# Cross-attention, then a top-2 mixture of experts with a shared expert

A Trainium2 kernel in raw Bass, and a series of changes to it. Each change is traced through the code, then its result is given.

The kernel runs one layer over 16 tiles of 128 tokens: cross-attention onto 77 keys with 16 heads and a residual sum, then a gated feed-forward with eight routed experts and one shared expert. The tensor engine multiplies into eight PSUM banks, the scalar engine does exponentials, activations and copies, the vector engine does statistics, sums and the low halves of split operands, and the pool engine does masks, scales, weight splits and indirect transfers. Tokens are scattered into per-expert lists in DRAM; 55 items follow, 9 shared tiles, 39 expert tiles and 7 more shared tiles, in a loop that runs `gate_up` two items ahead of `down`. At the end the expert rows come back into `sum_tiles`, are added to `resid`, and are stored to `out`. All order across engines comes from counted semaphores, and buffers such as `x2_t`, `w_hi` and the PSUM banks are reused for later phases.

## The inputs

The reference program's inputs, by name, type and shape:

~~~text
x: float32 [2, 1024, 256]
ctx_1024: float32 [2, 77, 256]
L0_xattn_w_q: float32 [256, 256]
L0_xattn_w_k: float32 [256, 256]
L0_xattn_w_v: float32 [256, 256]
L0_xattn_w_o: float32 [256, 256]
L0_ffn_gate_w: float32 [8, 256]
L0_ffn_w1: float32 [8, 256, 256]
L0_ffn_w2: float32 [8, 256, 256]
L0_ffn_w3: float32 [8, 256, 256]
L0_ffn_sw1: float32 [256, 256]
L0_ffn_sw2: float32 [256, 256]
L0_ffn_sw3: float32 [256, 256]
L0_ffn_expert_bias: float32 [8]
~~~

## The kernel

This version passes the check below. Parts that the changes do not touch are left out, as marked.

~~~python
import numpy as np
import concourse.bass as bass
from concourse import mybir
F32 = mybir.dt.float32
F32R = mybir.dt.float32r
BF16 = mybir.dt.bfloat16
I32 = mybir.dt.int32
U32 = mybir.dt.uint32
ALU = mybir.AluOpType
ACT = mybir.ActivationFunctionType
AXX = mybir.AxisListType.X
P = 128
BATCH, SEQ, DIM = 2, 1024, 256
KEYS, HEADS = 77, 16
HD = DIM // HEADS
TOKENS = BATCH * SEQ
TILES = TOKENS // P
TILES_PER_BATCH = SEQ // P
KT = DIM // P
EXPERTS, TOPK = 8, 2
EPS = 1e-5
BANK = 512
HEADS_PER_BANK = 4
BANK_COLS = HEADS_PER_BANK * KEYS
HALF_COLS = HEADS * KEYS // 2
CHUNKS = -(-HEADS * KEYS // P)
WHOLE_CHUNKS, CHUNK_REST = divmod(HEADS * KEYS, P)
PCOLS = CHUNKS * P
VHEADS = 3
VN = CHUNKS * VHEADS
VW = VHEADS * HD
HV = HD + 1
VALUE_SPLIT = 8
SPLIT_FROM, SPLIT_PARTS = 2, (3, 3, 3, 3, 3, 3, 3, 2, 2, 2)
SCATTERS = {10: (0,), 11: (1,), 12: (2, 3), 14: (4, 5), 15: (6, 7)}
SHARED_SPLIT = {12: (0, 1), 14: (2, 3)}
SPLIT_BESIDE = {2: 6, 3: 7, 4: 8, 13: 9, 17: 10, 21: 11, 25: 12, 48: 13, 49: 14, 50: 15}
HOME = (2, 3, 0, 1, 4, 5, 2, 3, 4, 5, 2, 3, 4, 5, 2, 3)
UP = 2 * DIM
EW = KT * UP + KT * DIM
REGION = TOKENS + P
EXPERT, SCORE, ID_EVEN, ID_ODD = DIM, DIM + 2, DIM + 4, DIM + 5
ROW = DIM + 6
ROW_BUFS = 8
LIST_BUFS = 4
RESULTS = TOPK * TOKENS
TILES_B = TOPK * TOKENS // P + EXPERTS - 1
PART = 512
PARTS = (EXPERTS + 1) * EW // PART
PART_ORDER = tuple(range(EXPERTS * EW // PART, PARTS)) + tuple(range(EXPERTS * EW // PART))
SHARED_PARTS = EW // PART
STAGES = 4
PIECE = 256
GROUPS = ((0, 4), (4, 4), (8, 2), (10, 2), (12, 2), (14, 2))
PROJECTED = (8, 12, 14, 15, 16, 16)
EARLY = 9
ITEMS = TILES + TILES_B
LAST_EXPERT = EARLY + TILES_B - 1
POOL_SUMS = 4
SUM_GROUPS = ((0, 2), (2, 2), (4, 2), (6, 2), (8, 1), (9, 2), (11, 2), (13, 2), (15, 1))
LOGIT_COL, COUNT_COL = DIM, DIM + 32
RANK_COL, PEAK_COL = DIM, DIM
TABLE_LINKS = 13
WARM_UP = 7
TURNED_BANK = (0, 2, 3)
def head_base(c):
    return min(P * c // KEYS, HEADS - VHEADS)
def group_ending(t):
    for g, (first, n) in enumerate(GROUPS):
        if first + n - 1 == t:
            return g
    return None
CHOICE, MASKS, PLACES = 4, 5, 6
def group_of(t):
    return max(g for g, (first, _) in enumerate(GROUPS) if first <= t)
def shared_tile(n):
    if n < EARLY:
        return n
    return n - TILES_B if n > LAST_EXPERT else None
def item_of(t):
    return t if t < EARLY else t + TILES_B
def split_beside(n):
    return SPLIT_BESIDE.get(n)
def need(eng, semaphore, value):
    if value > 0:
        eng.wait_ge(semaphore, value)
def live(t):
    return 0 <= t < TILES
def parts_at(i):
    if not 0 <= i - SPLIT_FROM < len(SPLIT_PARTS):
        return []
    done = sum(SPLIT_PARTS[:i - SPLIT_FROM])
    return list(range(done, done + SPLIT_PARTS[i - SPLIT_FROM]))
def cols(n, width=DIM):
    return bass.ds(n * width, width)
def v3(t, a):
    return t.rearrange("p (a b) -> p a b", a=a)
def layer_kernel(nc, x, xt, ctxt, wqt, wkt, wvt, wot, gatet, bias, wffn, out):
    def sb(name, n, dt=F32):
        return nc.alloc_sbuf_tensor(name, [P, n], dt)
    lists = nc.dram_tensor("lists", [EXPERTS * REGION + P, ROW], F32, kind="Internal").ap()
    results = nc.dram_tensor("results", [RESULTS + 2 * P, DIM], F32, kind="Internal").ap()
    resid = sb("resid", TILES * DIM)
    value_rows = nc.dram_tensor("value_rows", [BATCH, HEADS * KEYS, HD], F32, kind="Internal").ap()
# ... lines 105 to 173 left out
    list_rows = probs[:, 0:LIST_BUFS * ROW]
    y_rows = probs_t[:, 0:2 * DIM]
    passed = probs_t[:, 2 * DIM:2 * DIM + TILES_B * EXPERTS]
    passed_n = probs_t[:, 2 * DIM + TILES_B * EXPERTS:2 * DIM + 2 * TILES_B * EXPERTS]
    sum_tiles = w_hi[:, 0:TILES * TOPK * DIM].bitcast(F32).rearrange("p (t w) -> p t w", t=TILES)
    psum = nc.alloc_psum_tensor("psum", [P, 8 * BANK], F32)
    bank = [psum[:, n * BANK:(n + 1) * BANK] for n in range(8)]
    o_b, q_b, a_b, r_b = bank[4:8]
    hidden_b, ht_b, y_b = (bank[1], bank[0]), bank[3], bank[2]
    score_view = (psum[:, 0:4 * BANK].rearrange("p (g c) -> p g c", g=4)[:, :, 0:BANK_COLS]
                  .rearrange("p g (h k) -> p g h k", k=KEYS))
    s = {name: nc.alloc_semaphore(name) for name in (
        "x0_in x1_in x2_in x3_in xt0_in xt1_in xt2_in xt3_in ctx_in wk_in wq_in wv_in wo_in gate_in bias_in "
        "w_in0 w_in1 w_in2 w_in3 split_hi split_lo "
        "filled masked pads_done k_ps k_high k_low k_masked head_rows v_ps v_out v_stored v_in0 v_in1 v_done "
        "mean_ps centred "
        "ln1_step rstd1_done q_ps q_high q_low s_ps maxed peak_ps peak_out shifted exped pt_ps pt_out "
        "pv_ps inv_done normed at_ps at_out o_ps x1_done ln2_step rstd2_done xn2_done "
        "t2_ps t2_out gate_ps tanh_g route_step rank_ps rank_read place_step dest_done "
        "scat0 scat1 scat2 scat3 scat4 scat5 scat6 scat7 counts_ps counted table_step pad_out "
        "x2_high x2_low b_in0 b_in1 b_in2 b_in3 b_t_ps b_x_high b_x_low b_h_ps b_silu b_hid b_ht_ps b_h_high b_h_low b_y_ps "
        "b_added b_y b_mine b_share b_meta b_out0 b_out1 "
        "c_in0 c_in1 c_in2 c_in3 c_in4 c_in5 c_in6 c_in7 c_in8 c_pool c_first c_sum c_out").split()}
    w_in, scat = [s[f"w_in{n}"] for n in range(STAGES)], [s[f"scat{n}"] for n in range(ROW_BUFS)]
    b_in, b_out = [s[f"b_in{n}"] for n in range(LIST_BUFS)], [s["b_out0"], s["b_out1"]]
    c_in = [s[f"c_in{n}"] for n in range(len(SUM_GROUPS))]
    links_of = [2 + 2 * n + 6 for _, n in GROUPS]
    links_before = [sum(links_of[:g]) for g in range(len(GROUPS))]
    with nc.Block() as block:
        @block.sync
        def _(sp):
            x_tiles = x.rearrange("(t p) d -> p t d", p=P)
            resid_tiles = resid[:, :].rearrange("p (t d) -> p t d", d=DIM)
            xt_tiles, turned = xt.rearrange("p (t d) -> p t d", d=DIM), v3(x_t[:, :], TILES)
            sp.dma_start(wk, wkt).then_inc(s["wk_in"], 16)
            sp.dma_start(turned[:, 0:1, :], xt_tiles[:, 0:1, :]).then_inc(s["xt0_in"], 16)
            sp.dma_start(resid_tiles[:, 0:1, :], x_tiles[:, 0:1, :]).then_inc(s["x0_in"], 16)
            sp.dma_start(turned[:, 1:3, :], xt_tiles[:, 1:3, :]).then_inc(s["xt1_in"], 16)
            sp.dma_start(resid_tiles[:, 1:3, :], x_tiles[:, 1:3, :]).then_inc(s["x1_in"], 16)
            sp.wait_ge(s["v_stored"], 16)
            sp.wait_ge(s["filled"], 17)
            for b in range(BATCH):
                to = v3(v_rows[b], CHUNKS)
                sp.dma_start(to[:, 0:WHOLE_CHUNKS, :], value_rows[b, 0:WHOLE_CHUNKS * P, :]
                             .rearrange("(c p) d -> p c d", p=P)).then_inc(s[f"v_in{b}"], 16)
                sp.dma_start(to[0:CHUNK_REST, WHOLE_CHUNKS, :],
                             value_rows[b, WHOLE_CHUNKS * P:, :]).then_inc(s[f"v_in{b}"], 16)
            sp.dma_start(turned[:, 3:9, :], xt_tiles[:, 3:9, :]).then_inc(s["xt2_in"], 16)
            sp.dma_start(wo[:, :], wot).then_inc(s["wo_in"], 16)
            sp.dma_start(resid_tiles[:, 3:9, :], x_tiles[:, 3:9, :]).then_inc(s["x2_in"], 16)
            for n, part in enumerate(PART_ORDER):
                if n == STAGES:
                    sp.dma_start(turned[:, 9:, :], xt_tiles[:, 9:, :]).then_inc(s["xt3_in"], 16)
                    sp.dma_start(resid_tiles[:, 9:, :], x_tiles[:, 9:, :]).then_inc(s["x3_in"], 16)
                need(sp, s["split_lo"], (n - STAGES + 1) * (PART // PIECE))
                sp.dma_start(w_stage[:, cols(n % STAGES, PART)],
                             wffn[:, cols(part, PART)]).then_inc(w_in[n % STAGES], 16)
            sp.wait_ge(s["pads_done"], 4)
            sp.dma_start(lists[EXPERTS * REGION:, :], pad_rows[:, :]).then_inc(s["pad_out"], 16)
            sp.wait_ge(s["counted"], 1)
            for e in range(EXPERTS):
                n_rows = sp.value_load(counts_i[0:1, e:e + 1])
                sp.dma_start(lists[bass.ds(n_rows + e * REGION, P), :], pad_rows[:, :]).then_inc(s["pad_out"], 16)
            sp.wait_ge(s["table_step"], TABLE_LINKS)
            sp.wait_ge(s["pad_out"], 16 * (EXPERTS + 1))
            for n in range(ROW_BUFS):
                sp.wait_ge(scat[n], 16 * TOPK * (TILES // ROW_BUFS))
            for j in range(TILES_B):
                row = sp.value_load(row_i[0:1, j:j + 1], min_val=0, max_val=EXPERTS * REGION)
                need(sp, s["b_t_ps"], j - LIST_BUFS + 1)
                need(sp, s["b_meta"], j - LIST_BUFS + 1)
                sp.dma_start(list_rows[:, cols(j % LIST_BUFS, ROW)],
                             lists[bass.ds(row, P), :]).then_inc(b_in[j % LIST_BUFS], 16)
            for par in range(2):
                sp.wait_ge(b_out[par], 16 * ((TILES_B + 1 - par) // 2))
            token_rows = results[0:RESULTS, :].rearrange("(t k) d -> t (k d)", k=TOPK)
            token_tiles = token_rows.rearrange("(t p) w -> p t w", p=P)
            for n, (t, tiles) in enumerate(SUM_GROUPS):
                sp.dma_start(sum_tiles[:, t:t + tiles, :], token_tiles[:, t:t + tiles, :]).then_inc(c_in[n], 16)
            out_tiles = out.rearrange("(t p) d -> p t d", p=P)
            for n, (t, tiles) in enumerate(SUM_GROUPS):
                sp.wait_ge(s["c_sum"], n + 1)
                sp.dma_start(out_tiles[:, t:t + tiles, :], resid_tiles[:, t:t + tiles, :]).then_inc(s["c_out"], 16)
            sp.wait_ge(s["c_out"], 16 * len(SUM_GROUPS))
        @block.gpsimd
        def _(pool):
            fills = ((ident, 0.0), (head_of, 1.0), (mean_of, 1.0 / DIM), (val_mask, 1.0), (upper, 1.0), (ones, 1.0),
                     (silu_table, 0.0), (ones_e, 1.0), (minus_half, -0.5), (row_max, 0.0), (v_rows0, 0.0), (act_s, 0.0))
            for t, value in fills:
                pool.memset(t[:, :], value).then_inc(s["filled"], 1)
            pool.memset(probs[:, HEADS * KEYS:PCOLS], 0.0).then_inc(s["filled"], 1)
            for t, pitch, n in ((iota_e, 1, EXPERTS), (iota_m, P, TILES), (iota_j, 1, TILES_B)):
                pool.iota(t[:, :], pattern=[[pitch, n]], base=0, channel_multiplier=0,
                          allow_small_or_imprecise_dtypes=True).then_inc(s["filled"], 1)
            pool.iota(ids[:, :], pattern=[[P * TOPK, TILES]], base=0, channel_multiplier=TOPK,
                      allow_small_or_imprecise_dtypes=True).then_inc(s["filled"], 1)
            pool.wait_ge(s["filled"], 17)
            def cut(t, op, fill, base, pattern, per_partition):
                pool.affine_select(out=t, in_=t, compare_op=op, fill=fill, base=base, pattern=[pattern],
                                   channel_multiplier=per_partition).then_inc(s["masked"], 1)
            cut(ident[:, :], ALU.not_equal, 1.0, 0, [-1, P], 1)
            cut(head_of[:, :], ALU.is_ge, 0.0, 0, [-HD, 2 * HEADS_PER_BANK], 1)
            pool.wait_ge(s["masked"], 2)
            cut(head_of[:, :], ALU.is_ge, 0.0, HD - 1, [HD, 2 * HEADS_PER_BANK], -1)
            pool.wait_ge(s["masked"], 3)
            pool.tensor_tensor(head_mask[:, :], head_of[:, 0:HEADS_PER_BANK], head_of[:, HEADS_PER_BANK:],
                               ALU.add).then_inc(s["masked"], 1)
            for c in range(CHUNKS):
                cut(val_mask[:, cols(c, VHEADS)], ALU.is_ge, 0.0, P * c - KEYS * head_base(c),
                    [-KEYS, VHEADS], 1)
            pool.wait_ge(s["masked"], 4 + CHUNKS)
            for c in range(CHUNKS):
                cut(val_mask[:, cols(c, VHEADS)], ALU.is_ge, 0.0, KEYS * head_base(c) + KEYS - 1 - P * c,
                    [KEYS, VHEADS], -1)
            cut(upper[:, :], ALU.is_ge, 0.0, -1, [1, P], -1)
            for a, b, value in ((0, ROW, 0.0), (EXPERT, EXPERT + TOPK, -1.0)):
                need(pool, s["pads_done"], 1 if a else 0)
                pool.memset(pad_rows[:, a:b], value).then_inc(s["pads_done"], 1)
            for a, extra in ((ID_EVEN, 0), (ID_ODD, P)):
                pool.iota(pad_rows[:, a:a + 1], pattern=[[0, 1]], base=RESULTS + extra, channel_multiplier=1,
                          allow_small_or_imprecise_dtypes=True).then_inc(s["pads_done"], 1)
            def query_scale(t):
                pool.wait_ge(s["ln1_step"], 3 * (t + 1))
                pool.tensor_tensor(rstd1[:, t:t + 1], ve1[:, t:t + 1], minus_half[:, :],
                                   ALU.pow).then_inc(s["rstd1_done"], 1)
            def norm_scale(t):
                pool.wait_ge(s["ln2_step"], 4 * (t + 1))
                pool.tensor_tensor(rstd2[:, t:t + 1], ve2[:, t:t + 1], minus_half[:, :],
                                   ALU.pow).then_inc(s["rstd2_done"], 1)
                pool.wait_ge(s["rstd2_done"], 2 * t + 1)
                pool.tensor_tensor(shift2[:, t:t + 1], minus_mean[:, t:t + 1], rstd2[:, t:t + 1],
                                   ALU.mult).then_inc(s["rstd2_done"], 1)
# ... lines 306 to 313 left out
            def low_part(n):
                pool.wait_ge(s["split_hi"], n + 1)
                for piece in range(PART // PIECE):
                    to = bass.ds(PART_ORDER[n] * PART + piece * PIECE, PIECE)
                    of = bass.ds((n % STAGES) * PART + piece * PIECE, PIECE)
                    pool.tensor_tensor(w_lo[:, to], w_stage[:, of], w_hi[:, to].bitcast(F32),
                                       ALU.subtract).then_inc(s["split_lo"], 1)
# ... lines 321 to 343 left out
            for j in range(TILES_B):
                par = j % 2
                pool.wait_ge(s["b_y"], j + 1)
                pool.indirect_dma_start(
                    results, bass.IndirectOffsetOnAxis(ap=place[:, j:j + 1], axis=0),
                    y_rows[:, cols(par)], None).then_inc(b_out[par], 16)
            for g in range(POOL_SUMS):
                t, tiles = SUM_GROUPS[g]
                rows_b = sum_tiles[:, t:t + tiles, :]
                pool.wait_ge(c_in[g], 16)
                for u in range(tiles):
                    pool.tensor_tensor(x2_t[:, cols(t + u)], rows_b[:, u, 0:DIM], rows_b[:, u, DIM:],
                                       ALU.add).then_inc(s["c_pool"], 1)
        @block.scalar
        def _(act):
            act.dma_start(ctx_t, ctxt).then_inc(s["ctx_in"], 16)
            act.dma_start(wq[:, :], wqt).then_inc(s["wq_in"], 16)
            act.dma_start(wv, wvt).then_inc(s["wv_in"], 16)
            act.dma_start(gate[:, :], gatet).then_inc(s["gate_in"], 16)
            act.dma_start(bias_b[:, :], bias.partition_broadcast(P)).then_inc(s["bias_in"], 16)
            def copied(to, source, ready, value, done):
                act.wait_ge(s[ready], value)
                act.activation(to, source, ACT.Copy).then_inc(s[done], 1)
            act.wait_ge(s["k_ps"], 1)
            act.activation(k_raw_hi, r_b[:, 0:2 * BATCH * KEYS], ACT.Copy,
                           scale=float(HD) ** -0.5).then_inc(s["k_high"], 1)
            def peaks(i):
                copied(peak_t[:, :], q_b[:, PEAK_COL:PEAK_COL + P], "peak_ps", i + 1, "peak_out")
            def exponentials(i, g):
                if g == 0:
                    act.wait_ge(s["shifted"], i + 1)
                    act.wait_ge(s["rstd1_done"], i + 1)
                act.activation(v3(probs[:, cols(g, HALF_COLS)], 2),
                               v3(psum[:, 2 * g * BANK:2 * (g + 1) * BANK], 2)[:, :, 0:BANK_COLS],
                               ACT.Exp, scale=rstd1[:, i:i + 1]).then_inc(s["exped"], 1)
            def probs_out(i, g):
                n = min(BANK, PCOLS - BANK * g)
                copied(probs_t[:, BANK * g:BANK * g + n], bank[TURNED_BANK[g]][:, 0:n], "pt_ps", 3 * i + g + 1, "pt_out")
            def high_parts(parts):
                for n in parts:
                    act.wait_ge(w_in[n % STAGES], 16 * (n // STAGES + 1))
                    act.activation(w_hi[:, cols(PART_ORDER[n], PART)], w_stage[:, cols(n % STAGES, PART)],
                                   ACT.Copy).then_inc(s["split_hi"], 1)
            def tokens_t(t):
                copied(x2_t[:, cols(t)], r_b[:, 0:DIM], "t2_ps", t + 1, "t2_out")
            def logits(t):
                g = group_ending(t)
                if g is not None:
                    act.wait_ge(s["gate_ps"], t + 1)
                    n = GROUPS[g][1] * EXPERTS
                    act.activation(th[:, 0:n], r_b[:, LOGIT_COL:LOGIT_COL + n], ACT.Tanh,
                                   scale=0.5).then_inc(s["tanh_g"], 1)
            def normed_rows(t):
                slot = t % ROW_BUFS
                act.wait_ge(s["rstd2_done"], 2 * t + 2)
                need(act, scat[slot], 16 * TOPK * (t // ROW_BUFS))
                act.activation(rows[:, slot * ROW:slot * ROW + DIM], resid[:, cols(t)], ACT.Identity,
                               scale=rstd2[:, t:t + 1], bias=shift2[:, t:t + 1]).then_inc(s["xn2_done"], 1)
# ... lines 402 to 409 left out
            def x_high(j):
                act.wait_ge(s["b_t_ps"], j + 1)
                act.activation(x2_hi[:, cols(j % 2)], q_b[:, 0:DIM], ACT.Copy).then_inc(s["b_x_high"], 1)
            def silu(n):
                act.wait_ge(s["b_h_ps"], n + 1)
                need(act, s["b_hid"], n)
                gates = hidden_b[n % 2][:, 0:DIM]
                if shared_tile(n) is not None:
                    act.activation(act_s[:, :], gates, ACT.Silu).then_inc(s["b_silu"], 1)
                else:
                    j = n - EARLY
                    act.wait_ge(s["b_meta"], j + 1)
                    act.activation(act_s[:, :], gates, ACT.Silu, scale=share[:, j:j + 1]).then_inc(s["b_silu"], 1)
            def step_b(n):
                copied(h_hi[:, :], ht_b[:, 0:DIM], "b_ht_ps", n + 1, "b_h_high")
                if n + 3 < ITEMS and shared_tile(n + 3) is None:
                    x_high(n + 3 - EARLY)
                if n + 2 < ITEMS:
                    silu(n + 2)
                beside = split_beside(n)
                if beside is not None:
                    shared_high(beside)
                if shared_tile(n) is None:
                    j = n - EARLY
                    act.wait_ge(s["b_y_ps"], n + 1)
                    need(act, b_out[j % 2], (j - j % 2) * 8)
                    act.activation(y_rows[:, cols(j % 2)], y_b[:, 0:DIM], ACT.Copy,
                                   scale=share[:, j:j + 1]).then_inc(s["b_y"], 1)
# ... lines 438 to 475 left out
            copied(h_hi[:, :], ht_b[:, 0:DIM], "b_ht_ps", 1, "b_h_high")
            normed_rows(TILES - 1)
            silu(2)
            tokens_t(TILES - 1)
            logits(TILES - 1)
            copied(h_hi[:, :], ht_b[:, 0:DIM], "b_ht_ps", 2, "b_h_high")
            silu(3)
            for n in range(2, ITEMS):
                step_b(n)
        @block.vector
        def _(dve):
            tt, stt, ts = dve.tensor_tensor, dve.scalar_tensor_tensor, dve.tensor_scalar
            def values(b):
                dve.wait_ge(s[f"v_in{b}"], 32)
                to = v3(vals[:, cols(b, VN * HV)], VN)
                source = v3(v_rows[b], CHUNKS)
                for h in range(VHEADS):
                    tt(to[:, h::VHEADS, 0:HD], source, val_mask[:, h::VHEADS].unsqueeze(2)
                       .to_broadcast([P, CHUNKS, HD]), ALU.mult).then_inc(s["v_done"], 1)
                dve.tensor_copy(to[:, :, HD:HV], val_mask[:, :].unsqueeze(2)).then_inc(s["v_done"], 1)
            def keys(b):
                for half in range(2):
# ... lines 498 to 503 left out
            def stats_first(t):
                first_of = {0: "x0_in", 1: "x1_in", 3: "x2_in", 9: "x3_in"}
                if t in first_of:
                    dve.wait_ge(s[first_of[t]], 16)
                dve.bn_stats(stats1[:, :], resid[:, cols(t)]).then_inc(s["ln1_step"], 1)
            def stats_mean(t):
                dve.wait_ge(s["ln1_step"], 3 * t + 1)
                dve.bn_aggr(mv1[:, 2 * t:2 * t + 2], stats1[:, :]).then_inc(s["ln1_step"], 1)
            def stats_variance(t):
                dve.wait_ge(s["ln1_step"], 3 * t + 2)
                ts(ve1[:, t:t + 1], mv1[:, 2 * t + 1:2 * t + 2], EPS, None, ALU.add).then_inc(s["ln1_step"], 1)
            def residual(t):
                x1 = resid[:, cols(t)]
                dve.wait_ge(s["o_ps"], t + 1)
                tt(x1, x1, a_b[:, 0:DIM], ALU.add).then_inc(s["x1_done"], 1)
                dve.wait_ge(s["x1_done"], t + 1)
                dve.bn_stats(stats2[:, :], x1).then_inc(s["ln2_step"], 1)
            def residual_mean(t):
                dve.wait_ge(s["ln2_step"], 4 * t + 1)
                dve.bn_aggr(mv2[:, 2 * t:2 * t + 2], stats2[:, :]).then_inc(s["ln2_step"], 1)
            def residual_variance(t):
                dve.wait_ge(s["ln2_step"], 4 * t + 2)
                ts(ve2[:, t:t + 1], mv2[:, 2 * t + 1:2 * t + 2], EPS, None, ALU.add).then_inc(s["ln2_step"], 1)
                ts(minus_mean[:, t:t + 1], mv2[:, 2 * t:2 * t + 1], -1.0, None, ALU.mult).then_inc(s["ln2_step"], 1)
            def divided(t):
                heads = v3(o_b[:, 0:HEADS * HV], HEADS)
                dve.wait_ge(s["pv_ps"], t + 1)
                dve.reciprocal(row_inv[:, :].unsqueeze(2), heads[:, :, HD:HV]).then_inc(s["inv_done"], 1)
                dve.wait_ge(s["inv_done"], t + 1)
                tt(v3(attn[:, :], HEADS), heads[:, :, 0:HD],
                   row_inv[:, :].unsqueeze(2).to_broadcast([P, HEADS, HD]), ALU.mult).then_inc(s["normed"], 1)
            def query_low(t):
                dve.wait_ge(s["q_high"], t + 1)
                tt(q_lo[:, :], q_b[:, 0:DIM], q_hi[:, :].bitcast(F32), ALU.subtract).then_inc(s["q_low"], 1)
# ... lines 538 to 590 left out
            def placed(g):
# ... lines 592 to 596 left out
                dve.wait_ge(s["rank_read"], g + 1)
                dve.tensor_reduce(v3(ranks2[:, 0:n * TOPK], n), to, axis=AXX, op=ALU.add).then_inc(s["place_step"], 1)
                dve.tensor_copy(meta[:, :, ID_EVEN:ID_ODD + 1],
                                ids[:, first:first + n].unsqueeze(2).to_broadcast([P, n, 2])).then_inc(s["place_step"], 1)
# ... lines 601 to 606 left out
            def shared_low(t):
                dve.wait_ge(s["x2_high"], t + 1)
                tt(shared_lo[t], x2_t[:, cols(t)], shared_hi[t].bitcast(F32),
                   ALU.subtract).then_inc(s["x2_low"], 1)
            dve.wait_ge(s["masked"], 1)
            dve.tensor_reduce(head_row[:, :], ident[:, :].rearrange("p (g j) -> p j g", g=4)[:, 0:HEADS_PER_BANK, :],
                              axis=AXX, op=ALU.add).then_inc(s["head_rows"], 1)
            dve.wait_ge(s["head_rows"], 1)
            ts(v3(of_head[:, :], HEADS_PER_BANK), head_row[:, :].unsqueeze(2)
               .to_broadcast([P, HEADS_PER_BANK, KEYS]), -1.0, None, ALU.mult).then_inc(s["head_rows"], 1)
            dve.wait_ge(s["k_high"], 1)
            stt(k_raw_lo, r_b[:, 0:2 * BATCH * KEYS], float(HD) ** -0.5, k_raw_hi.bitcast(F32),
                ALU.mult, ALU.subtract).then_inc(s["k_low"], 1)
            dve.wait_ge(s["mean_ps"], 1)
            tt(v3(wq_c[:, :], KT), v3(wq[:, :], KT), a_b[:, 0:DIM].unsqueeze(1).to_broadcast([P, KT, DIM]),
               ALU.subtract).then_inc(s["centred"], 1)
            dve.wait_ge(s["masked"], 4)
            dve.wait_ge(s["k_low"], 1)
            keys(0)
            query_low(0)
            stats_first(0)
            stats_mean(0)
            stats_variance(0)
            for i in range(TILES):
                dve.wait_ge(s["s_ps"], i + 1)
                if i == 0:
                    dve.wait_ge(s["filled"], 17)
                dve.tensor_reduce(v3(row_max[:, :], 4)[:, :, 0:HEADS_PER_BANK], score_view,
                                  axis=AXX, op=ALU.max).then_inc(s["maxed"], 1)
                if live(i - 2):
                    residual(i - 2)
                    residual_mean(i - 2)
                    residual_variance(i - 2)
                placing = group_ending(i - PLACES)
                if placing is not None:
                    ranks_picked(placing)
                if live(i - 1):
                    divided(i - 1)
# ... lines 645 to 666 left out
            def x_low(j):
                par = j % 2
                dve.wait_ge(s["b_x_high"], j + 1)
                tt(x2_lo[:, cols(par)], q_b[:, 0:DIM], x2_hi[:, cols(par)].bitcast(F32),
                   ALU.subtract).then_inc(s["b_x_low"], 1)
            def hidden(n):
# ... lines 673 to 676 left out
                if shared_tile(n) is not None:
                    tt(to, act_s[:, :], up, ALU.mult).then_inc(s["b_hid"], 1)
                else:
                    j = n - EARLY
                    stt(to, up, share[:, j:j + 1], act_s[:, :], ALU.mult, ALU.mult).then_inc(s["b_hid"], 1)
            def h_low(n):
                dve.wait_ge(s["b_h_high"], n + 1)
                tt(h_lo[:, :], ht_b[:, 0:DIM], h_hi[:, :].bitcast(F32), ALU.subtract).then_inc(s["b_h_low"], 1)
            def shared_added(n):
                dve.wait_ge(s["b_y_ps"], n + 1)
                acc = resid[:, cols(shared_tile(n))]
                tt(acc, acc, y_b[:, 0:DIM], ALU.add).then_inc(s["b_added"], 1)
            def mine(j):
                buf = j % LIST_BUFS
                dve.wait_ge(b_in[buf], 16 * (j // LIST_BUFS + 1))
                a = buf * ROW
                ts(is_mine[:, :], list_rows[:, a + EXPERT:a + EXPERT + TOPK], expert_f[:, j:j + 1], None,
                   ALU.is_equal).then_inc(s["b_mine"], 1)
            def my_share(j):
                a = (j % LIST_BUFS) * ROW
                dve.wait_ge(s["b_mine"], j + 1)
                tt(shares[:, :], is_mine[:, :], list_rows[:, a + SCORE:a + SCORE + TOPK],
                   ALU.mult).then_inc(s["b_share"], 1)
                a += (ID_EVEN, ID_ODD)[j % 2]
                tt(place[:, j:j + 1], list_rows[:, a:a + 1], is_mine[:, 1:2], ALU.add).then_inc(s["b_share"], 1)
                dve.wait_ge(s["b_share"], 2 * (j + 1))
                tt(share[:, j:j + 1], shares[:, 0:1], shares[:, 1:2], ALU.add).then_inc(s["b_meta"], 1)
            def step_b(n):
                h_low(n)
                m = n + 3
                expert = m < ITEMS and shared_tile(m) is None
                if expert:
                    mine(m - EARLY)
                if expert:
                    x_low(m - EARLY)
                    my_share(m - EARLY)
                if n + 2 < ITEMS:
                    hidden(n + 2)
                beside = split_beside(n)
                if beside is not None:
                    shared_low(beside)
                if shared_tile(n) is not None:
                    shared_added(n)
            before, before_last, last = range(len(GROUPS) - 3, len(GROUPS))
            residual(TILES - 2)
            residual_mean(TILES - 2)
            residual_variance(TILES - 2)
            route_masks(before)
            divided(TILES - 1)
            ranks_picked(before)
            placed(before)
# ... lines 728 to 801 left out
        def _(pe):
            mm = pe.matmul
            def product(to, stationary, moving, start=True, stop=True, group=True):
                (ah, al), (bh, bl) = stationary, moving
                mm(to, ah, bl, start=start, stop=False, skip_group_check=not group)
                mm(to, al, bh, start=False, stop=False, skip_group_check=not group)
                return mm(to, ah, bh, start=False, stop=stop and group, skip_group_check=not group)
            def transposed(to, source):
                for kt in range(KT):
                    last = pe.transpose(to[:, cols(kt, P)], source[:, cols(kt, P)], ident[:, :])
                return last
# ... lines 813 to 819 left out
            def queries(t):
# ... lines 821 to 824 left out
                for half in range(2):
                    for kt in range(KT):
                        last = mm(q_b[:, cols(half, P)], wq_c[:, kt * DIM + half * P:kt * DIM + (half + 1) * P],
                                  x_t[:, t * DIM + kt * P:t * DIM + (kt + 1) * P], start=kt == 0, stop=kt == KT - 1)
                last.then_inc(s["q_ps"], 1)
            def scores(t):
                batch = t // TILES_PER_BATCH
                pe.wait_ge(s["q_low"], t + 1)
                if t % TILES_PER_BATCH == 0:
                    pe.wait_ge(s["k_masked"], 4 * (batch + 1))
                for half in range(2):
                    need(pe, s["pt_out"], 3 * t + half - 1)
                    for r in range(2):
                        band = slice(64 * r, 64 * r + 64)
                        q = [v[band, cols(half, P)] for v in (q_hi, q_lo)]
                        k = [v[band, cols(batch * 2 + half, BANK_COLS)] for v in (k_hi, k_lo)]
                        last = product(bank[2 * r + half][:, 0:BANK_COLS], q, k, group=False)
                last.then_inc(s["s_ps"], 1)
            def peaks(t):
                pe.wait_ge(s["maxed"], t + 1)
                pe.transpose(q_b[:, PEAK_COL:PEAK_COL + P], row_max[:, :], ident[:, :]).then_inc(s["peak_ps"], 1)
            def shifted(t):
                pe.wait_ge(s["peak_out"], t + 1)
                if t == 0:
                    pe.wait_ge(s["head_rows"], 2)
                for g in range(4):
                    tile = slice(32 * g, 32 * (g + 1))
                    last = mm(bank[g][:, 0:BANK_COLS], peak_t[tile, :], of_head[tile, :], start=False, stop=True,
                              skip_group_check=True)
                last.then_inc(s["shifted"], 1)
            def probs_transposed(t, lo, hi):
                for c in range(lo, hi):
                    last = pe.transpose(bank[TURNED_BANK[c // 4]][:, cols(c % 4, P)], probs[:, cols(c, P)], ident[:, :])
                    if c % 4 == 3 or c == CHUNKS - 1:
                        last.then_inc(s["pt_ps"], 1)
            def attended(t, lo=0, hi=CHUNKS):
                batch = t // TILES_PER_BATCH
                if t % TILES_PER_BATCH == 0:
                    pe.wait_ge(s["v_done"], (VHEADS + 1) * (batch + 1))
                for c in range(lo, hi):
                    if c % 4 == 0:
                        pe.wait_ge(s["pt_out"], 3 * t + c // 4 + 1)
                    last = mm(o_b[:, head_base(c) * HV:(head_base(c) + VHEADS) * HV],
                              probs_t[:, cols(c, P)], vals[:, cols(batch * CHUNKS + c, VHEADS * HV)],
# ... lines 869 to 871 left out
            def attn_transposed(t):
                pe.wait_ge(s["normed"], t + 1)
                need(pe, s["x1_done"], t)
                transposed(a_b, attn).then_inc(s["at_ps"], 1)
            def projected(t):
                if t == 0:
# ... lines 878 to 913 left out
                              mask[:, cols(first + u, EXPERTS)].unsqueeze(1).to_broadcast([P, left, EXPERTS]),
                              start=False, stop=u == n - 2)
                last.then_inc(s["rank_ps"], 1)
            def counted():
                mm(r_b[:, COUNT_COL:COUNT_COL + EXPERTS], ones[:, :],
                   mask_sum[:, cols(len(GROUPS), EXPERTS)]).then_inc(s["counts_ps"], 1)
            pe.wait_ge(s["filled"], 3)
            for _ in range(WARM_UP):
                mm(bank[0][:, 0:P], mean_of[:, :], mean_of[:, :])
            pe.wait_ge(s["ctx_in"], 16)
            pe.wait_ge(s["wk_in"], 16)
            for half in range(2):
                for kt in range(KT):
                    last = mm(r_b[:, cols(half, BATCH * KEYS)],
                              wk[:, kt * DIM + half * P:kt * DIM + (half + 1) * P],
                              ctx_t[:, cols(kt, BATCH * KEYS)], start=kt == 0, stop=kt == KT - 1)
            last.then_inc(s["k_ps"], 1)
            pe.wait_ge(s["wq_in"], 16)
            for kt in range(KT):
                last = mm(a_b[:, 0:DIM], mean_of[:, :], wq[:, cols(kt)], start=kt == 0, stop=kt == KT - 1)
            last.then_inc(s["mean_ps"], 1)
            pe.wait_ge(s["centred"], 1)
            queries(0)
            values()
            for i in range(TILES):
# ... lines 939 to 953 left out
                if live(i - 4):
                    gates(i - 4)
                pe.wait_ge(s["exped"], 2 * i + 1)
                probs_transposed(i, 0, 4)
                if live(i - 1):
                    attn_transposed(i - 1)
                pe.wait_ge(s["exped"], 2 * i + 2)
                probs_transposed(i, 4, CHUNKS)
                if live(i - 3):
# ... lines 963 to 965 left out
            def rows_transposed(j):
                need(pe, s["b_x_low"], j)
                pe.wait_ge(b_in[j % LIST_BUFS], 16 * (j // LIST_BUFS + 1))
                transposed(q_b, list_rows[:, cols(j % LIST_BUFS, ROW)]).then_inc(s["b_t_ps"], 1)
            def first_column(n):
                if shared_tile(n) is not None:
                    return EXPERTS * EW
                j = n - EARLY
                return pe.value_load(column_i[0:1, j:j + 1], min_val=0, max_val=(EXPERTS - 1) * EW)
            def gate_up(n, column):
# ... lines 976 to 979 left out
                else:
                    pe.wait_ge(s["x2_low"], t + 1)
                    x = shared_hi[t], shared_lo[t]
                for kt in range(KT):
                    last = product(hidden_b[n % 2], [v[:, cols(kt, P)] for v in x],
                                   [v[:, bass.ds(column + kt * UP, UP)] for v in (w_hi, w_lo)],
                                   start=kt == 0, stop=kt == KT - 1)
                last.then_inc(s["b_h_ps"], 1)
            ahead = [EXPERTS * EW]
            def hidden_transposed(n):
                pe.wait_ge(s["b_hid"], n + 1)
                transposed(ht_b, hid[:, cols(n % 2)]).then_inc(s["b_ht_ps"], 1)
            def down(n, column):
                pe.wait_ge(s["b_h_low"], n + 1)
                for kt in range(KT):
                    last = product(y_b[:, 0:DIM], [v[:, cols(kt, P)] for v in (h_hi, h_lo)],
                                   [v[:, bass.ds(column + KT * UP + kt * DIM, DIM)] for v in (w_hi, w_lo)],
                                   start=kt == 0, stop=kt == KT - 1)
                last.then_inc(s["b_y_ps"], 1)
            def step_b(n):
                hidden_transposed(n)
                if n + 3 < ITEMS and shared_tile(n + 3) is None:
                    if n + 3 == EARLY:
                        pe.wait_ge(s["split_lo"], PARTS * (PART // PIECE))
                        pe.wait_ge(s["table_step"], TABLE_LINKS)
                    rows_transposed(n + 3 - EARLY)
                if n + 2 < ITEMS:
                    gate_up(n + 2, ahead[0])
                column = first_column(n)
                if n + 3 < ITEMS:
                    ahead[0] = first_column(n + 3)
                down(n, column)
# ... lines 1012 to 1017 left out
            gate_up(0, shared)
            pe.wait_ge(s["rank_read"], len(GROUPS) - 2)
            attn_transposed(TILES - 1)
            gates(TILES - 3)
# ... lines 1022 to 1032 left out
            gate_up(3, shared)
            down(1, shared)
            ranks(len(GROUPS) - 1)
            counted()
            hidden_transposed(2)
            gate_up(4, shared)
            down(2, shared)
            for n in range(3, ITEMS):
                step_b(n)
_OUT = ((BATCH, SEQ, DIM), "float32")
def _partition_first(w_t):
    n = w_t.shape[-1]
    return np.ascontiguousarray(w_t.reshape(KT, P, n).transpose(1, 0, 2).reshape(P, KT * n))
def kernel(**inputs):
    import concourse.bacc as bacc
    from concourse.bass_utils import run_bass_kernel_spmd
    a = {k.removeprefix("L0_"): np.asarray(v) for k, v in inputs.items()}
    x = np.ascontiguousarray(a["x"].reshape(TOKENS, DIM))
    ctx = a["ctx_1024"].transpose(2, 0, 1)
    order = np.arange(DIM).reshape(2, 2, DIM // 4).transpose(1, 0, 2).reshape(DIM)
    def expert(w1, w3, w2):
        up = _partition_first(np.concatenate([w1.T, w3.T], axis=1))
        return np.concatenate([up, _partition_first(w2.T)], axis=1)
    experts = [expert(a["ffn_w1"][e], a["ffn_w3"][e], a["ffn_w2"][e]) for e in range(EXPERTS)]
    shared = expert(a["ffn_sw1"], a["ffn_sw3"], a["ffn_sw2"])
    arrays = {
        "in_x": x,
        "in_xt": np.ascontiguousarray(x.reshape(TILES, P, KT, P).transpose(3, 0, 2, 1).reshape(P, TILES * DIM)),
        "in_ctx": _partition_first(ctx.reshape(DIM, BATCH * KEYS)),
        "in_wq": _partition_first(a["xattn_w_q"].T[:, order]),
        "in_wk": _partition_first(a["xattn_w_k"].T[:, order]),
        "in_wv": _partition_first(a["xattn_w_v"].T),
        "in_wo": _partition_first(a["xattn_w_o"].T),
        "in_gate": _partition_first(a["ffn_gate_w"].T),
        "in_bias": np.ascontiguousarray(a["ffn_expert_bias"]),
        "in_ffn": np.ascontiguousarray(np.concatenate(experts + [shared], axis=1)),
    }
    nc = bacc.Bacc("TRN2", target_bir_lowering=False, num_devices=1)
    args = [nc.dram_tensor(n, v.shape, mybir.dt.from_np(v.dtype), kind="ExternalInput").ap()
            for n, v in arrays.items()]
    out = nc.dram_tensor("out_x", (TOKENS, DIM), mybir.dt.from_np(np.dtype(_OUT[1])), kind="ExternalOutput").ap()
# ... lines 1074 to 1077 left out
~~~

## The check

Each version is built for the chip and then run in the instruction-level simulator with its race detector on. The run must end, and the outputs must be finite and agree with the reference within bounds. A version can fail by a data race (a PSUM bank conflict among them), a semaphore race, a deadlock, NaN or inf, wrong values, a read of memory that it has not written, or a refusal by the build. The simulator fills memory that was never written with NaN and refuses most reads of bytes that still belong to an earlier tile.

## Change 1, to the kernel above

~~~diff
--- before.py
+++ after.py
@@ -920,6 +920,10 @@
             pe.wait_ge(s["filled"], 3)
             for _ in range(WARM_UP):
                 mm(bank[0][:, 0:P], mean_of[:, :], mean_of[:, :])
+            pe.wait_ge(s["wq_in"], 16)
+            for kt in range(KT):
+                last = mm(a_b[:, 0:DIM], mean_of[:, :], wq[:, cols(kt)], start=kt == 0, stop=kt == KT - 1)
+            last.then_inc(s["mean_ps"], 1)
             pe.wait_ge(s["ctx_in"], 16)
             pe.wait_ge(s["wk_in"], 16)
             for half in range(2):
~~~

The change adds, before the key projection, a copy of the matmuls that put the column means of `wq` into `a_b` and increment `mean_ps`, and leaves the later copy in place. Two things are to be checked: whether the later matmuls into `a_b` are ordered against the vector engine's read of `a_b` behind `mean_ps`, and whether `wq_in` reaches 16 without anything that the tensor engine does later.

`a_b` is bank 6. Two groups of `KT` = 2 matmuls now write it, one before the key projection and one after, and each ends with `last.then_inc(s["mean_ps"], 1)`. The vector engine reads `a_b` for `wq_c` behind `dve.wait_ge(s["mean_ps"], 1)`, a count that the first group meets alone. Its earlier `dve.wait_ge(s["k_high"], 1)` goes back through `act.wait_ge(s["k_ps"], 1)` to the last key matmul, and no further. The second group follows that matmul on the tensor engine, and `pe.wait_ge(s["centred"], 1)` stands only after the group. Nothing orders the second group against the read.

`wq_in` is raised by `act.dma_start(wq[:, :], wqt).then_inc(s["wq_in"], 16)`, which has no wait in front of it, so both tensor-engine waits pass and the second holds nothing back.

The subtraction can therefore read bank 6 while the second group writes it. That the group rewrites equal values does not help: the Trainium skill's PSUM page says that two engines on one bank and quadrant collide, and that the colliding read can return wrong data.

Verdict: it fails with a data race.

Result: the version failed with a data race.

~~~text
PsumBankConflict: PSUM bank conflict (core 0): DVE READ(psum) and the earlier PE WRITE(psum) both use PSUM bank 6, partitions 0-31, and nothing orders them: the earlier instruction is PE instruction #15 and engine DVE is only synchronized with PE instructions through #13. Two engines may not access one 2048-byte PSUM bank within the same 32-partition quadrant at the same time, reads included and whether or not their bytes overlap (here partitions 0-127 on PE and 0-127 on DVE): the bank is one single-ported RAM per partition and the hardware does not arbitrate. On trn2 the NEFF runs to completion and NRT reports TRAINIUM_NC_ERROR_TYPE_PSUM_COLLISION (NRT_EXEC_COMPLETED_WITH_ERR, code 1004), a colliding read can return corrupted data and a colliding Activation or DVE write is mostly dropped; measured for every pairing of a PE write, an Activation read or write and a DVE read or write in one block, clean across quadrants and across banks. Order the two with a semaphore wait, or put them on different banks. (neuron-cc's scheduler fences such pairs, in a pass concourse does not run; Tile serializes the accesses to each PSUM bank.)
[cut]
~~~

## Change 2, to the kernel above

This one passes the check and is taken as given; later changes start from it.

~~~diff
--- before.py
+++ after.py
@@ -56,8 +56,10 @@
 EARLY = 9
 ITEMS = TILES + TILES_B
 LAST_EXPERT = EARLY + TILES_B - 1
-POOL_SUMS = 4
-SUM_GROUPS = ((0, 2), (2, 2), (4, 2), (6, 2), (8, 1), (9, 2), (11, 2), (13, 2), (15, 1))
+POOL_SUMS = 5
+SUM_GROUPS = ((0, 2), (2, 2), (4, 2), (6, 2), (8, 2), (10, 2), (12, 1))
+PSUM_TILES = (13, 14, 15)
+READS = SUM_GROUPS + tuple((t, 1) for t in PSUM_TILES)
 LOGIT_COL, COUNT_COL = DIM, DIM + 32
 RANK_COL, PEAK_COL = DIM, DIM
 TABLE_LINKS = 13
@@ -180,6 +182,7 @@
     bank = [psum[:, n * BANK:(n + 1) * BANK] for n in range(8)]
     o_b, q_b, a_b, r_b = bank[4:8]
     hidden_b, ht_b, y_b = (bank[1], bank[0]), bank[3], bank[2]
+    last_y = {PSUM_TILES[0]: bank[4], PSUM_TILES[1]: bank[6], PSUM_TILES[2]: bank[7]}
     score_view = (psum[:, 0:4 * BANK].rearrange("p (g c) -> p g c", g=4)[:, :, 0:BANK_COLS]
                   .rearrange("p g (h k) -> p g h k", k=KEYS))
     s = {name: nc.alloc_semaphore(name) for name in (
@@ -192,11 +195,11 @@
         "t2_ps t2_out gate_ps tanh_g route_step rank_ps rank_read place_step dest_done "
         "scat0 scat1 scat2 scat3 scat4 scat5 scat6 scat7 counts_ps counted table_step pad_out "
         "x2_high x2_low b_in0 b_in1 b_in2 b_in3 b_t_ps b_x_high b_x_low b_h_ps b_silu b_hid b_ht_ps b_h_high b_h_low b_y_ps "
-        "b_added b_y b_mine b_share b_meta b_out0 b_out1 "
-        "c_in0 c_in1 c_in2 c_in3 c_in4 c_in5 c_in6 c_in7 c_in8 c_pool c_first c_sum c_out").split()}
+        "b_added b_y b_mine b_share b_meta b_out0 b_out1 last_ps last_out "
+        "c_in0 c_in1 c_in2 c_in3 c_in4 c_in5 c_in6 c_in7 c_in8 c_in9 c_pool c_first c_sum c_out").split()}
     w_in, scat = [s[f"w_in{n}"] for n in range(STAGES)], [s[f"scat{n}"] for n in range(ROW_BUFS)]
     b_in, b_out = [s[f"b_in{n}"] for n in range(LIST_BUFS)], [s["b_out0"], s["b_out1"]]
-    c_in = [s[f"c_in{n}"] for n in range(len(SUM_GROUPS))]
+    c_in = [s[f"c_in{n}"] for n in range(len(READS))]
     links_of = [2 + 2 * n + 6 for _, n in GROUPS]
     links_before = [sum(links_of[:g]) for g in range(len(GROUPS))]
     with nc.Block() as block:
@@ -248,13 +251,13 @@
                 sp.wait_ge(b_out[par], 16 * ((TILES_B + 1 - par) // 2))
             token_rows = results[0:RESULTS, :].rearrange("(t k) d -> t (k d)", k=TOPK)
             token_tiles = token_rows.rearrange("(t p) w -> p t w", p=P)
-            for n, (t, tiles) in enumerate(SUM_GROUPS):
+            for n, (t, tiles) in enumerate(READS):
                 sp.dma_start(sum_tiles[:, t:t + tiles, :], token_tiles[:, t:t + tiles, :]).then_inc(c_in[n], 16)
             out_tiles = out.rearrange("(t p) d -> p t d", p=P)
             for n, (t, tiles) in enumerate(SUM_GROUPS):
                 sp.wait_ge(s["c_sum"], n + 1)
                 sp.dma_start(out_tiles[:, t:t + tiles, :], resid_tiles[:, t:t + tiles, :]).then_inc(s["c_out"], 16)
-            sp.wait_ge(s["c_out"], 16 * len(SUM_GROUPS))
+            sp.wait_ge(s["c_out"], 16 * len(READS))
         @block.gpsimd
         def _(pool):
             fills = ((ident, 0.0), (head_of, 1.0), (mean_of, 1.0 / DIM), (val_mask, 1.0), (upper, 1.0), (ones, 1.0),
@@ -351,6 +354,7 @@
                 t, tiles = SUM_GROUPS[g]
                 rows_b = sum_tiles[:, t:t + tiles, :]
                 pool.wait_ge(c_in[g], 16)
+                pool.wait_ge(s["x2_low"], t + tiles)
                 for u in range(tiles):
                     pool.tensor_tensor(x2_t[:, cols(t + u)], rows_b[:, u, 0:DIM], rows_b[:, u, DIM:],
                                        ALU.add).then_inc(s["c_pool"], 1)
@@ -482,6 +486,11 @@
             silu(3)
             for n in range(2, ITEMS):
                 step_b(n)
+            for n, t in enumerate(PSUM_TILES):
+                act.wait_ge(s["last_ps"], n + 1)
+                act.activation(resid[:, cols(t)], last_y[t][:, 0:DIM], ACT.Copy).then_inc(s["last_out"], 1)
+                act.wait_ge(s["last_out"], n + 1)
+                act.dma_start(out[t * P:(t + 1) * P, :], resid[:, cols(t)]).then_inc(s["c_out"], 16)
         @block.vector
         def _(dve):
             tt, stt, ts = dve.tensor_tensor, dve.scalar_tensor_tensor, dve.tensor_scalar
@@ -715,7 +724,7 @@
                 beside = split_beside(n)
                 if beside is not None:
                     shared_low(beside)
-                if shared_tile(n) is not None:
+                if shared_tile(n) is not None and shared_tile(n) not in last_y:
                     shared_added(n)
             before, before_last, last = range(len(GROUPS) - 3, len(GROUPS))
             residual(TILES - 2)
@@ -991,11 +1000,20 @@
                 transposed(ht_b, hid[:, cols(n % 2)]).then_inc(s["b_ht_ps"], 1)
             def down(n, column):
                 pe.wait_ge(s["b_h_low"], n + 1)
+                to = last_y.get(shared_tile(n), y_b)
                 for kt in range(KT):
-                    last = product(y_b[:, 0:DIM], [v[:, cols(kt, P)] for v in (h_hi, h_lo)],
+                    last = product(to[:, 0:DIM], [v[:, cols(kt, P)] for v in (h_hi, h_lo)],
                                    [v[:, bass.ds(column + KT * UP + kt * DIM, DIM)] for v in (w_hi, w_lo)],
-                                   start=kt == 0, stop=kt == KT - 1)
+                                   start=kt == 0, stop=kt == KT - 1, group=to is y_b)
                 last.then_inc(s["b_y_ps"], 1)
+            def last_summed(n):
+                t = PSUM_TILES[n]
+                to, rows_b = last_y[t][:, 0:DIM], sum_tiles[:, t, :]
+                mm(to, ident[:, :], resid[:, cols(t)], start=False, stop=False, skip_group_check=True)
+                pe.wait_ge(c_in[len(SUM_GROUPS) + n], 16)
+                mm(to, ident[:, :], rows_b[:, 0:DIM], start=False, stop=False, skip_group_check=True)
+                mm(to, ident[:, :], rows_b[:, DIM:], start=False, stop=True,
+                   skip_group_check=True).then_inc(s["last_ps"], 1)
             def step_b(n):
                 hidden_transposed(n)
                 if n + 3 < ITEMS and shared_tile(n + 3) is None:
@@ -1039,6 +1057,8 @@
             down(2, shared)
             for n in range(3, ITEMS):
                 step_b(n)
+            for n in range(len(PSUM_TILES)):
+                last_summed(n)
 _OUT = ((BATCH, SEQ, DIM), "float32")
 def _partition_first(w_t):
     n = w_t.shape[-1]
~~~

## Change 3, on top of change 2

~~~diff
--- before.py
+++ after.py
@@ -190,7 +190,7 @@
         "w_in0 w_in1 w_in2 w_in3 split_hi split_lo "
         "filled masked pads_done k_ps k_high k_low k_masked head_rows v_ps v_out v_stored v_in0 v_in1 v_done "
         "mean_ps centred "
-        "ln1_step rstd1_done q_ps q_high q_low s_ps maxed peak_ps peak_out shifted exped pt_ps pt_out "
+        "ln1_step rstd1_done q_ps q_high q_low s_first s_ps maxed peak_ps peak_out shifted exped pt_ps pt_out "
         "pv_ps inv_done normed at_ps at_out o_ps x1_done ln2_step rstd2_done xn2_done "
         "t2_ps t2_out gate_ps tanh_g route_step rank_ps rank_read place_step dest_done "
         "scat0 scat1 scat2 scat3 scat4 scat5 scat6 scat7 counts_ps counted table_step pad_out "
@@ -637,11 +637,13 @@
             stats_mean(0)
             stats_variance(0)
             for i in range(TILES):
-                dve.wait_ge(s["s_ps"], i + 1)
                 if i == 0:
                     dve.wait_ge(s["filled"], 17)
-                dve.tensor_reduce(v3(row_max[:, :], 4)[:, :, 0:HEADS_PER_BANK], score_view,
-                                  axis=AXX, op=ALU.max).then_inc(s["maxed"], 1)
+                for half in range(2):
+                    dve.wait_ge(s["s_ps" if half else "s_first"], i + 1)
+                    dve.tensor_reduce(v3(row_max[:, :], 4)[:, 2 * half:2 * half + 2, 0:HEADS_PER_BANK],
+                                      score_view[:, 2 * half:2 * half + 2],
+                                      axis=AXX, op=ALU.max).then_inc(s["maxed"], 1)
                 if live(i - 2):
                     residual(i - 2)
                     residual_mean(i - 2)
@@ -842,15 +844,15 @@
                 if t % TILES_PER_BATCH == 0:
                     pe.wait_ge(s["k_masked"], 4 * (batch + 1))
                 for half in range(2):
-                    need(pe, s["pt_out"], 3 * t + half - 1)
+                    need(pe, s["pt_out"], 3 * t - 2 * (1 - half))
                     for r in range(2):
                         band = slice(64 * r, 64 * r + 64)
                         q = [v[band, cols(half, P)] for v in (q_hi, q_lo)]
                         k = [v[band, cols(batch * 2 + half, BANK_COLS)] for v in (k_hi, k_lo)]
-                        last = product(bank[2 * r + half][:, 0:BANK_COLS], q, k, group=False)
-                last.then_inc(s["s_ps"], 1)
+                        last = product(bank[2 * half + r][:, 0:BANK_COLS], q, k, group=False)
+                    last.then_inc(s["s_ps" if half else "s_first"], 1)
             def peaks(t):
-                pe.wait_ge(s["maxed"], t + 1)
+                pe.wait_ge(s["maxed"], 2 * (t + 1))
                 pe.transpose(q_b[:, PEAK_COL:PEAK_COL + P], row_max[:, :], ident[:, :]).then_inc(s["peak_ps"], 1)
             def shifted(t):
                 pe.wait_ge(s["peak_out"], t + 1)
@@ -1069,7 +1071,6 @@
     a = {k.removeprefix("L0_"): np.asarray(v) for k, v in inputs.items()}
     x = np.ascontiguousarray(a["x"].reshape(TOKENS, DIM))
     ctx = a["ctx_1024"].transpose(2, 0, 1)
-    order = np.arange(DIM).reshape(2, 2, DIM // 4).transpose(1, 0, 2).reshape(DIM)
     def expert(w1, w3, w2):
         up = _partition_first(np.concatenate([w1.T, w3.T], axis=1))
         return np.concatenate([up, _partition_first(w2.T)], axis=1)
@@ -1079,8 +1080,8 @@
         "in_x": x,
         "in_xt": np.ascontiguousarray(x.reshape(TILES, P, KT, P).transpose(3, 0, 2, 1).reshape(P, TILES * DIM)),
         "in_ctx": _partition_first(ctx.reshape(DIM, BATCH * KEYS)),
-        "in_wq": _partition_first(a["xattn_w_q"].T[:, order]),
-        "in_wk": _partition_first(a["xattn_w_k"].T[:, order]),
+        "in_wq": _partition_first(a["xattn_w_q"].T),
+        "in_wk": _partition_first(a["xattn_w_k"].T),
         "in_wv": _partition_first(a["xattn_w_v"].T),
         "in_wo": _partition_first(a["xattn_w_o"].T),
         "in_gate": _partition_first(a["ffn_gate_w"].T),
~~~

The change gives each half of `scores` two adjacent banks, lets the row maximum start per half behind `s_first` and `s_ps`, and drops the column reordering of the query and key weights. Two things are to be checked: whether each half's `pt_out` threshold covers the last reads of the banks it writes, and whether the unpermuted weights put every head where `score_view` and `vals` expect it.

In the previous tile `TURNED_BANK` = (0, 2, 3) receives the transposed probabilities, and `probs_out` brings `pt_out` to 3t-2, 3t-1 and 3t as it finishes banks 0, 2 and 3. Half 0 now writes banks 0 and 1 behind `3 * t - 2 * (1 - half)` = 3t-2. That covers bank 0; bank 1 was last read by `exponentials(t - 1, 0)`, which precedes those transposes through `exped`. Half 1 writes banks 2 and 3 behind 3t, as late as both reads, and the version it starts from waited for 3t there too. The first maximum reads banks 0 and 1 while half 1 fills 2 and 3, so no bank is shared; `maxed` rises twice per tile and `peaks` waits for `2 * (t + 1)`.

Each 64-row band holds four heads of 16 columns. In natural order, half and band (0,0), (0,1), (1,0), (1,1) carry heads 0-3, 4-7, 8-11 and 12-15, and `bank[2 * half + r]` sends them to banks 0 to 3. `score_view` counts heads bank by bank, and `in_wv` was never permuted, so `vals` matches.

Verdict: it passes the check.

Result: the version passed the check.

## Change 4, on top of change 2

~~~diff
--- before.py
+++ after.py
@@ -354,7 +354,6 @@
                 t, tiles = SUM_GROUPS[g]
                 rows_b = sum_tiles[:, t:t + tiles, :]
                 pool.wait_ge(c_in[g], 16)
-                pool.wait_ge(s["x2_low"], t + tiles)
                 for u in range(tiles):
                     pool.tensor_tensor(x2_t[:, cols(t + u)], rows_b[:, u, 0:DIM], rows_b[:, u, DIM:],
                                        ALU.add).then_inc(s["c_pool"], 1)
~~~

The change removes the pool's wait on `x2_low` before it writes its sums into `x2_t`. Two things are to be checked: whether the remaining waits, through `b_y`, `b_out` and `c_in`, order each pool write after the read of the same `x2_t` columns in `shared_low`, and whether they also order it after the reads of those columns by the scalar and tensor engines.

The pool reaches its sums only after its loop has passed `pool.wait_ge(s["b_y"], j + 1)` for j = 38. The 39th `b_y` follows `act.wait_ge(s["b_y_ps"], n + 1)` for item 47, so `down(47)` is complete. On the tensor engine `gate_up(48)` runs in `step_b(46)`, ahead of `down(47)`; item 48 is shared tile 9, so `pe.wait_ge(s["x2_low"], t + 1)` has already required 10. The five groups write tiles 0 to 9, whose `shared_low` reads are those ten increments. `c_in` comes later still, since its loads wait for both `b_out` totals, 320 and 304.

The scalar engine's split of a tile raises `x2_high`, and `shared_low` begins with `dve.wait_ge(s["x2_high"], t + 1)`, so ten `x2_low` increments imply ten finished scalar reads. The gate matmuls of tiles 0 to 11 are issued by `gates(i - 4)` in the attention loop, long ahead of `down(47)`. The Trainium skill's TensorE page states that matmuls complete in program order, so `b_y_ps` 48 covers them. Each pool write follows every read of its columns.

Verdict: it passes the check.

Result: the version passed the check.
